# A change to a kernel

A Trainium2 kernel in raw Bass. Each change is traced through the code before it is run; then its result is given, and at the end why.

## The inputs

From the reference program:

~~~python
kernel_name = 'mk_decoder_preln_d2_seqx_r4_0ae1ba'
~~~

The reference program's inputs, by name, type and shape:

~~~text
x: float32 [2, 1024, 256]
ctx_1024: float32 [2, 77, 256]
mask_BxS2_bf0: bool [2, 77]
L0_attn_norm_w: float32 [256]
L0_attn_W_in: float32 [1024, 256]
L0_attn_conv_w: float32 [512, 1, 4]
L0_attn_conv_b: float32 [512]
L0_attn_W_x: float32 [192, 512]
L0_attn_W_dt: float32 [512, 64]
L0_attn_b_dt: float32 [512]
L0_attn_A_log: float32 [512, 64]
L0_attn_Dp: float32 [512]
L0_attn_W_out: float32 [256, 512]
L0_xattn_W_q: float32 [256, 256]
L0_xattn_W_k: float32 [256, 256]
L0_xattn_W_v: float32 [256, 256]
L0_xattn_W_o: float32 [256, 256]
L0_ffn_ln1_w: float32 [256]
L0_ffn_ln1_b: float32 [256]
L0_ffn_ln2_w: float32 [256]
L0_ffn_ln2_b: float32 [256]
L0_ffn_conv_w: float32 [256, 1, 3]
L0_ffn_attn_w: float32 [256, 768]
L0_ffn_proj_w: float32 [256, 256]
L0_ffn_router_w: float32 [256, 4]
L0_ffn_expert_wv: float32 [4, 256, 2048]
L0_ffn_expert_proj: float32 [4, 1024, 256]
L1_attn_w_qkv: float32 [768, 256]
L1_attn_w_proj: float32 [256, 256]
L1_attn_b_proj: float32 [256]
L1_xattn_W: float32 [256, 256]
L1_xattn_b: float32 [256]
L1_ffn_W1: float32 [1024, 256]
L1_ffn_b1: float32 [1024]
L1_ffn_W2: float32 [256, 1024]
L1_ffn_b2: float32 [256]
~~~

## The kernel

This version passes the check below. Parts that the changes do not touch are left out, as marked.

~~~python
from contextlib import ExitStack
import concourse.bass as bass
from concourse import mybir
F32 = mybir.dt.float32
BF16 = mybir.dt.bfloat16
I32 = mybir.dt.int32
ALU = mybir.AluOpType
ACT = mybir.ActivationFunctionType
AX = mybir.AxisListType
P = 128
B, T, D = 2, 1024, 256
N = B * T
C = D // P
W = 512
NCH = N // W
CPB = T // W
DI, DS, DC, DR = 512, 64, 4, 64
CI = DI // P
H, DK = 16, 16
S2 = 77
E_, FF = 4, 1024
TAPS = 3
EPS = 1e-5
EPS_F32 = 1.1920929e-07
NEG = -1e30
# ... lines 26 to 30 left out
    def __init__(self, sem):
        self.sem, self.base = sem, 0
    def at(self, k):
        return self.base + k
    def passed(self, k):
        self.base += k
class Core:
    def __init__(self, nc, ctx):
        self.nc, self.ctx, self.signals, self.names = nc, ctx, {}, 0
    def sb(self, name, shape, dt=F32, ctx=None):
        self.names += 1
        return (ctx or self.ctx).enter_context(self.nc.sbuf_tensor(f"{name}_{self.names}", shape, dt))
    def sig(self, name):
        if name not in self.signals:
            self.signals[name] = Signal(self.ctx.enter_context(self.nc.semaphore(name)))
        return self.signals[name]
# ... lines 47 to 58 left out
def norm(k, src, dst, centre=True, eps=EPS, weight=None, bias=None, loads=(), later=(), later_in=None, fills=()):
    nc, ps = k.nc, k.ps
# ... lines 61 to 65 left out
    with ExitStack() as ctx:
# ... lines 67 to 72 left out
        VAR = NCH
# ... lines 74 to 76 left out
        if loads:
            moved = k.sig("moved")
            @block.sync
            def _(sp):
                for to, source in loads:
                    sp.dma_start(to, source).then_inc(moved.sem, 16)
                for to, source in later:
                    sp.dma_start(to, source).then_inc(later_in.sem, 16)
                sp.wait_ge(moved.sem, moved.at(16 * len(loads)))
        @block.tensor
        def _(pe):
            if centre:
                for c in range(NCH):
# ... lines 90 to 92 left out
                    mm.then_inc(mean_ready.sem, 1)
            for c in range(NCH):
                pe.wait_ge(squared.sem, squared.at(c + 1))
                for b in range(C):
                    mm = pe.matmul(ps[:, VAR + c, :], k.inv[:, :], sq[:, c, b, :], start=(b == 0), stop=(b == C - 1))
                mm.then_inc(var_ready.sem, 1)
        @block.vector
        def _(dve):
# ... lines 101 to 105 left out
            for c in range(NCH):
                dve.wait_ge(var_ready.sem, var_ready.at(c + 1))
                dve.wait_ge(root_squared.sem, root_squared.at(c + 1))
                dve.scalar_tensor_tensor(rstd[:, c, :], ps[:, VAR + c, :], float(eps), r0sq[:, c, :],
                                         ALU.add, ALU.mult).then_inc(newton.sem, 1)
                dve.wait_ge(newton.sem, newton.at(c + 1))
                dve.tensor_scalar(rstd[:, c, :], rstd[:, c, :], -0.5, 1.5, ALU.mult, ALU.add).then_inc(corrected.sem, 1)
# ... lines 113 to 119 left out
        def _(act):
            def affine_chunk(c):
# ... lines 122 to 125 left out
                for b in range(C):
                    x = dst[:, b, c * W:(c + 1) * W]
                    act.activation(x, x, ACT.Identity, scale=weight[:, b:b + 1],
                                   bias=bias[:, b:b + 1] if bias is not None else 0.0).then_inc(normed.sem, 1)
# ... lines 130 to 133 left out
            for c in range(NCH):
                act.wait_ge(var_ready.sem, var_ready.at(c + 1))
                act.activation(r0[:, c, :], ps[:, VAR + c, :], ACT.Abs_reciprocal_sqrt,
                               bias=k.eps[:, 0:1] if eps == EPS else k.eps[:, 1:2]).then_inc(root_ready.sem, 1)
# ... lines 138 to 143 left out
        def _(pool):
            for n, (to, value) in enumerate(fills):
                pool.memset(to, value).then_inc(filled.sem, 1)
# ... lines 147 to 164 left out
    if loads:
        moved.passed(16 * len(loads))
    filled.passed(len(fills))
class Tile:
    def __init__(self, products, engine, take, rows=P, cols=W, then=None):
# ... lines 170 to 177 stand in the diff
    if pending:
        tiles = tiles + pending.tiles
    summed = k.sig("summed")
    taken = {"act": k.sig("taken_act"), "dve": k.sig("taken_dve")}
    followed, went_by = k.sig("followed"), k.sig("went_by")
    done = {"act": 0, "dve": 0}
    count = []
    for t in tiles:
        done[t.engine] += 1
        count.append(done[t.engine])
    with nc.Block() as block:
        @block.tensor
        def _(pe):
            for n, t in enumerate(tiles):
# ... lines 192 to 199 stand in the diff
                mm.then_inc(summed.sem, 1)
        def take_all(eng, name):
            for n, t in enumerate(tiles):
                if pending and name == "dve" and n == min(own, banks):
                    pending.normalise(eng)
                if t.engine == name:
                    eng.wait_ge(summed.sem, summed.at(n + 1))
                    t.take(eng, ps[0:t.rows, n % banks, 0:t.cols]).then_inc(taken[name].sem, 1)
# ... lines 208 to 214 left out
        def _(dve):
            for n, step in enumerate(beside):
# ... lines 217 to 220 left out
        if pending:
            @block.sync
            def _(sp):
                pending.fetch(sp)
    summed.passed(len(tiles))
    went_by.passed(len(beside))
    followed.passed(sum(1 for t in tiles if t.then))
    for name in taken:
# ... lines 229 to 236 stand in the diff
    return lambda eng, bank: eng.tensor_copy(dst, bank)
def steps(k, name, ops):
    chain = k.sig(name)
    with k.nc.Block() as block:
        def run(eng, mine):
            for n, (who, call) in enumerate(ops):
                if who == mine:
                    if n:
                        eng.wait_ge(chain.sem, chain.at(n))
                    call(eng).then_inc(chain.sem, 1)
            eng.wait_ge(chain.sem, chain.at(len(ops)))
        @block.vector
        def _(dve):
            run(dve, "dve")
        @block.scalar
        def _(act):
            run(act, "act")
        @block.gpsimd
        def _(pool):
            run(pool, "pool")
    chain.passed(len(ops))
# ... lines 258 to 272 left out
def mamba(k, a):
    X = k.X
    with ExitStack() as ctx:
        XN = k.sb("XN", [P, C, N], ctx=ctx)
# ... lines 277 to 281 left out
        A = k.sb("A", [P, CI, DS], ctx=ctx)
        rms_w = k.sb("rms_w", [P, C], ctx=ctx)
        norm(k, X, XN, loads=[(w_in[:], a["w_in"]), (w_x[:], a["w_x"]), (w_dt[:], a["w_dt"]), (w_out[:], a["w_out"]),
                              (vec[:], a["mamba_vec"]), (A[:], a["a_log"]), (rms_w[:], a["rms_w"])])
        add_into(k, X, XN)
        norm(k, XN, XN, centre=False, eps=EPS_F32, weight=rms_w)
# ... lines 288 to 291 left out
def mamba_batch(k, b, XN, w_in, w_x, w_dt, w_out, vec, A, diag, ctx):
    X = k.X
# ... lines 294 to 302 left out
    tiles = []
    for h in range(CPB):
        for m in range(C):
            prods = [(w_out[:, c, m * P:(m + 1) * P], du[:, c, h * W:(h + 1) * W]) for c in range(CI)]
# ... lines 307 to 309 left out
def scan_inputs(k, b, XN, w_in, w_x, w_dt, vec, A, diag, zs, u, delta, du, c_hm, c_lo, ctx):
    nc, ps = k.nc, k.ps
# ... lines 312 to 318 left out
    PAIRS, ROOM = len(LOG1P_PAIRS), 3
# ... lines 320 to 339 left out
        cols, part = slice(h * W, (h + 1) * W), slice(0, DVE_PART)
        x, e, p = delta[:, part, cols], e_[:, h, part, :], poly[:, part, :]
        n = h * SOFT_DVE
        for f, (_, b) in enumerate(LOG1P_PAIRS):
# ... lines 344 to 356 left out
        cols, part = slice(h * W, (h + 1) * W), slice(DVE_PART, CI)
# ... lines 358 to 367 left out
        for f, (_, b) in enumerate(LOG1P_PAIRS):
# ... lines 369 to 474 left out
                dve.wait_ge(summed.sem, summed.at(index["C", h, 0] + 1))
# ... lines 476 to 532 left out
def scan(k, b, A, delta, du, u, c_hm, c_lo, diag, zs, ctx):
    nc, ps = k.nc, k.ps
    UN = 4
# ... lines 536 to 549 left out
    ACC, DEC, CB = 0, 4, 7
# ... lines 551 to 572 left out
    with nc.Block() as block:
# ... lines 574 to 696 left out
        def _(pe):
# ... lines 698 to 714 left out
            def sum_states(q, i, j, part, weighed, summed):
                pe.wait_ge(weighed.sem, number(q, i, weighed.at(j + 3)))
                for c in part:
                    mm = pe.matmul(ps[:, ACC + c, :], k.ident[:, :], hc[:, j % 2, c, :], start=False, stop=False,
                                   skip_group_check=True)
                mm.then_inc(summed.sem, 1)
# ... lines 721 to 741 left out
    dbu_ready.passed(STATES)
    c_ready.passed(STATES)
    carried.passed(DS + 2)
    for s in (weighed_dve, weighed_pool, summed_dve, summed_pool):
# ... lines 746 to 797 stand in the diff
                    pe.wait_ge(weighed.sem, weighed.at(2 * s - 1))
# ... lines 799 to 806 stand in the diff
                    m = 2 * s + j // 2
                    mm = pe.matmul(ps[:, 2 * (m % 3) + j % 2, first:first + P], k.ident16[:], k.early_query[:],
# ... lines 809 to 821 stand in the diff
            scores(0)
            for s in range(NS):
                if s + 1 < NS:
                    scores(s + 1)
                sums(s)
# ... lines 827 to 833 stand in the diff
                act.activation(prob[0:krows, m % 4, :, first:W],
                               ps[0:krows, 2 * (m % 3):2 * (m % 3) + 2, first:W], ACT.Exp).then_inc(weighed.sem, 1)
        @block.vector
        def _(dve):
            for n in range(NG):
                dve.wait_ge(used.sem, used.at(ends[n]))
# ... lines 840 to 867 stand in the diff
    used.passed(NS)
# ... lines 869 to 930 stand in the diff
                    c, par = divmod(group, 2)
                    at = n * room
                    for j in range(STRIPS):
                        strip = slice(32 * j, 32 * j + 32)
                        mm = pe.matmul(ps[:, STRIPS * (f % 2) + j, at:at + m], qx[strip, par, c, t * P:(t + 1) * P],
                                       kx[strip, par, c, o:o + m], start=True, stop=True)
                        if not masked:
                            mm.then_inc(scored.sem, 1)
                    for j in range(STRIPS if masked else 0):
                        pe.matmul(ps[:, STRIPS * (f % 2) + j, at + m - P:at + m], k.ident16[:], k.late_key[:],
                                  start=False, stop=True, skip_group_check=True).then_inc(scored.sem, 1)
# ... lines 942 to 987 stand in the diff
    X = k.X
    with ExitStack() as ctx:
        XN = k.sb("XN", [P, C, N], ctx=ctx)
# ... lines 991 to 1017 stand in the diff
    with ExitStack() as ctx:
        H2 = k.sb("H2", [P, C, N], ctx=ctx)
        vec = k.sb("ffn_vec", [P, C, 4 + TAPS], ctx=ctx)
        with ExitStack() as c1:
            norm(k, X, H2, loads=[(vec[:], a["ffn_vec"])])
            HN = k.sb("HN", [P, C, N], ctx=c1)
            w = k.sb("w_attn", [P, C, 5 * D], ctx=c1)
            wo = k.sb("w_proj", [P, C, D], ctx=c1)
            rope = k.sb("rope", [P, 2, T], ctx=c1)
# ... lines 1027 to 1033 stand in the diff
                    pending = causal_batch(k, b, HN, H2, vec, w, wo, rope, qs[b], recip, pending, c2)
            project(k, [], pending=pending)
        experts(k, a, H2, vec)
def causal_batch(k, b, HN, H2, vec, w, wo, rope, q, recip, pending, ctx):
    kk = k.sb("kk", [P, C, T], ctx=ctx)
    v = k.sb("v", [P, T // P, D], ctx=ctx)
    with ExitStack() as c2:
        hc = k.sb("hc", [P, C, T], ctx=c2)
        turned = k.sb("turned_qk", [P, 2, C, T], ctx=c2)
        ops = []
        for c in range(C):
            x = HN[:, c, b * T:(b + 1) * T]
            ops.append(("dve", lambda e, c=c, x=x: e.tensor_scalar(hc[:, c, :], x, vec[:, c, 6:7], None, ALU.mult)))
# ... lines 1047 to 1049 left out
        steps(k, "chain", ops)
        tiles = []
        for h in range(CPB):
            cols = slice(h * W, (h + 1) * W)
            for n, (dst, table, into) in enumerate(((q, 0, None), (turned[:, 0], 1, q), (kk, 0, None),
                                                    (turned[:, 1], 1, kk))):
                for m in range(C):
                    prods = [(w[:, c, n * D + m * P:n * D + (m + 1) * P], hc[:, c, cols]) for c in range(C)]
                    x, y = dst[:, m, cols], into[:, m, cols] if into else None
                    tiles.append(Tile(prods, "dve", lambda e, bank, x=x, table=table, cols=cols:
                                      e.tensor_tensor(x, bank, rope[:, table, cols], ALU.mult),
                                      then=(lambda e, x=x, y=y: e.tensor_tensor(y, y, x, ALU.add)) if into else None))
            for t in range(4 * h, 4 * h + 4):
# ... lines 1063 to 1069 stand in the diff
    TT = N // P
    NT = TT + E_ - 1
    with ExitStack() as ctx:
        wv = k.sb("w_wv", [P, E_ * C * 2 * FF], ctx=ctx)
        wp = k.sb("w_down", [P, E_ * FT * D], ctx=ctx)
        HN = k.sb("HN", [P, C, N], ctx=ctx)
        rows = k.sb("rows", [P, TT, D], ctx=ctx)
        wr = k.sb("w_router", [P, C, E_], ctx=ctx)
        before = k.sb("before", [P, P], ctx=ctx)
# ... lines 1079 to 1083 left out
        norm(k, H2, HN, weight=vec[:, :, 2], bias=vec[:, :, 3],
             loads=[(wr[:], a["router"]), (before[:], a["before"]), (counts[:], a["tile_counts"]),
                    (xs, k.zeros[:].rearrange("p (a d) -> p a d", a=1).broadcast_to([P, NT, D]))],
             later=[(wv[:], a["expert_wv"]), (wp[:], a["expert_proj"])], later_in=weights_in)
# ... lines 1088 to 1093 left out
        with nc.Block() as block:
# ... lines 1095 to 1101 left out
            def _(pe):
                for h in range(NCH):
                    pe.wait_ge(gathered[h].sem, gathered[h].at(16 * W // P))
                    for t in range(W // P):
                        for c in range(C):
                            mm = pe.transpose(ps[:, 2 * h + c, t * P:(t + 1) * P],
                                              rows[:, h * (W // P) + t, c * P:(c + 1) * P], k.ident[:])
                    mm.then_inc(turned.sem, 1)
            @block.vector
            def _(dve):
                for h in range(NCH):
                    dve.wait_ge(turned.sem, turned.at(h + 1))
                    x = X[:, :, h * W:(h + 1) * W]
                    dve.tensor_tensor(x, x, ps[:, 2 * h:2 * h + 2, :], ALU.add).then_inc(added.sem, 1)
# ... lines 1116 to 1119 left out
def sort_tokens(k, X, H2, HN, wr, before, counts, rows, slot, expert):
    nc, ps = k.nc, k.ps
    TT = N // P
    NT = TT + E_ - 1
    with ExitStack() as ctx:
# ... lines 1125 to 1142 left out
        with nc.Block() as block:
            @block.tensor
            def _(pe):
# ... lines 1146 to 1149 left out
                mm.then_inc(logits_ready.sem, 1)
                def turn(g):
# ... lines 1152 to 1157 left out
                    mm.then_inc(turned.sem, 1)
# ... lines 1159 to 1165 left out
            def _(act):
                for g in range(TT // 2):
                    act.wait_ge(turned.sem, turned.at(g + 1))
                    act.activation(rows[:, 2 * g:2 * g + 2, :], ps[:, 2 + g % 6, :].rearrange("p (t d) -> p t d", t=2),
                                   ACT.Copy).then_inc(rows_in.sem, 1)
# ... lines 1171 to 1223 left out
    def __init__(self, i, c):
        self.i, self.c = i, c
    def times(self, per, extra=0):
# ... lines 1227 to 1232 left out
def run_tiles(k, wv, wp, rows, slot, expert, weights_in, NT, ctx):
    nc, ps = k.nc, k.ps
    FT = FF // P
# ... lines 1236 to 1247 left out
    pair, gated, hidden = k.sig("pair"), k.sig("gated"), k.sig("hidden")
    hid_turned, hid_copied, down = k.sig("hid_turned"), k.sig("hid_copied"), k.sig("down")
    y_copied = k.sig("y_copied")
    HID, OUT, XT = 4, 6, 7
# ... lines 1252 to 1391 left out
def linear(k, a):
    nc, ps, X = k.nc, k.ps, k.X
    with ExitStack() as ctx:
        XN = k.sb("XN", [P, C, N], ctx=ctx)
        w = k.sb("w_qkv", [P, C, 3 * D], ctx=ctx)
        wo = k.sb("w_lproj", [P, C, D], ctx=ctx)
        bias = k.sb("lbias", [P, C], ctx=ctx)
        same = k.sb("same_head", [P, P], ctx=ctx)
        norm(k, X, XN, loads=[(w[:], a["lin_qkv"]), (wo[:], a["lin_proj"]), (bias[:], a["lin_bias"]),
                              (same[:], a["same_head"])])
# ... lines 1402 to 1405 left out
        tiles = []
# ... lines 1407 to 1421 left out
        steps(k, "chain", [("dve", lambda e: e.memset(ones[:], 1.0))])
        tiles = []
# ... lines 1424 to 1434 left out
        recip = k.sb("recip", [P, 2, W], ctx=ctx)
        summed, root, root_sq = k.sig("lin_summed"), k.sig("lin_root"), k.sig("lin_root_sq")
        newton, attended = k.sig("lin_newton"), k.sig("lin_attended")
        projected, added = k.sig("lin_projected"), k.sig("lin_added")
        SUM, Z, OUT = 0, 2, 4
# ... lines 1440 to 1501 left out
def cross_one(k, a):
    nc, ps, X = k.nc, k.ps, k.X
    G = W // P
    with ExitStack() as ctx:
        XN = k.sb("XN", [P, C, N], ctx=ctx)
        w = k.sb("w_one", [P, C, D], ctx=ctx)
        bias = k.sb("one_bias", [P, C], ctx=ctx)
        cx = k.sb("cx", [P, C, B * S2], ctx=ctx)
# ... lines 1510 to 1512 left out
        steps(k, "chain", [("dve", lambda e: e.memset(ct[:], 0.0))])
        norm(k, X, XN, loads=[(w[:], a["one_w"]), (bias[:], a["one_bias"]), (cx[:], a["ctx"]),
                              (ct[0:S2, :, :], a["ctx_rows"])]
             + [(mask_in[:, b, :], a["mask"][b:b + 1, :].broadcast_to([P, S2])) for b in range(B)])
        yp = k.sb("yp", [P, C, B * S2], ctx=ctx)
        xp = k.sb("xp", [P, C, N], ctx=ctx)
        steps(k, "chain", [("dve", lambda e: e.tensor_copy(mask[:], mask_in[:])),
                           ("dve", lambda e: e.tensor_scalar(mask[:], mask[:], -3e38, 10.0, ALU.mult, ALU.mult))])
        tiles = []
# ... lines 1522 to 1532 left out
        tiles = []
# ... lines 1534 to 1544 left out
        steps(k, "chain", [("dve", lambda e: e.tensor_reduce(tflat, flat, AX.X, ALU.max)),
                           ("dve", lambda e: e.tensor_tensor(flat, flat, tb, ALU.subtract)),
                           ("act", lambda e: e.activation(flat, flat, ACT.Exp)),
                           ("dve", lambda e: e.tensor_reduce(tflat, flat, AX.X, ALU.add)),
                           ("dve", lambda e: e.reciprocal(tflat, tflat)),
                           ("dve", lambda e: e.tensor_tensor(flat, flat, tb, ALU.mult)),
                           ("dve", lambda e: e.memset(pt[:], 0.0))])
        turned, copied = k.sig("turned"), k.sig("pt_copied")
        with nc.Block() as block:
            @block.tensor
            def _(pe):
                for h in range(NCH):
                    for g in range(G):
                        mm = pe.transpose(ps[0:S2, h, g * P:(g + 1) * P], sc[:, h, g, :], k.ident[:])
                    mm.then_inc(turned.sem, 1)
            @block.scalar
            def _(act):
                for h in range(NCH):
                    act.wait_ge(turned.sem, turned.at(h + 1))
                    act.activation(pt[0:S2, h, :], ps[0:S2, h, :], ACT.Copy).then_inc(copied.sem, 1)
        turned.passed(NCH)
        copied.passed(NCH)
        tiles = []
# ... lines 1568 to 1579 left out
def feed_forward(k, a):
    X = k.X
    FT = FF // P
    with ExitStack() as ctx:
        XN = k.sb("XN", [P, C, N], ctx=ctx)
# ... lines 1585 to 1588 left out
        norm(k, X, XN, loads=[(w1[:], a["ff_w1"]), (w2[:], a["ff_w2"]), (b1[:], a["ff_b1"]), (b2[:], a["ff_b2"])])
        s = k.sb("tern_s", [P, 2], ctx=ctx)
        r = k.sb("tern_r", [P, 2], ctx=ctx)
        room = k.sb("tern_room", [P, C * FF], ctx=ctx)
        steps(k, "chain", [("dve", lambda e: e.tensor_reduce(s[:, 0:1], w1[:], AX.X, ALU.add, apply_absolute_value=True)),
                           ("dve", lambda e: e.tensor_reduce(s[:, 1:2], w2[:], AX.X, ALU.add, apply_absolute_value=True))])
        project(k, [Tile([(k.inv[:], s[:])], "dve", lambda e, bank: e.tensor_scalar(
            r[:], bank, D / (D * FF), 1e-8, ALU.mult, ALU.max), cols=2)])
        steps(k, "chain", [("dve", lambda e: e.reciprocal(r[:], r[:]))]
              + [("dve", step) for step in ternary_steps(w1[:], r[:, 0:1], room[:])])
        hid = k.sb("ff_hid", [P, FT, N], ctx=ctx)
        tiles = []
        for h in range(NCH):
            cols = slice(h * W, (h + 1) * W)
            for f in range(FT):
                prods = [(w1[:, c * FF + f * P:c * FF + (f + 1) * P], XN[:, c, cols]) for c in range(C)]
                tiles.append(Tile(prods, "act", lambda e, bank, f=f, cols=cols: e.activation(
                    hid[:, f, cols], bank, ACT.Gelu, bias=b1[:, f:f + 1])))
        project(k, tiles, beside=ternary_steps(w2[:], r[:, 1:2], room[:]))
        tiles = []
        for h in range(NCH):
            cols = slice(h * W, (h + 1) * W)
            for m in range(C):
                prods = [(w2[:, f * D + m * P:f * D + (m + 1) * P], hid[:, f, cols]) for f in range(FT)]
# ... lines 1613 to 1616 left out
def build(nc, a, out, stages=None):
    ctx = ExitStack()
    with ctx:
        k = Core(nc, ctx)
        k.ps = ctx.enter_context(nc.psum_tensor("ps", [P, 8, W], F32))
        k.X = k.sb("X", [P, C, N])
        k.ident = k.sb("ident", [P, P])
# ... lines 1624 to 1626 left out
        k.roots = k.sb("roots", [P, len(LOG1P_PAIRS)])
        k.c_rows = nc.dram_tensor("c_rows", (B, DS, T), F32).ap()
        k.b_rows = nc.dram_tensor("b_rows", (B, DS, T), F32).ap()
        k.ident16 = k.sb("ident16", [P, P], BF16)
# ... lines 1631 to 1637 stand in the diff
        with ExitStack() as setup:
            masks = k.sb("masks", [P, 2, P], ctx=setup)
            load(k, [(k.X[:], a["x"]), (k.ident[:], a["ident"]), (masks[:], a["masks"]), (k.heads[:], a["heads"])])
            steps(k, "chain", [
# ... lines 1642 to 1645 left out
            ] + [
                ("dve", lambda e, f=f, a=a: e.memset(k.roots[:, f:f + 1], a)) for f, (a, _) in enumerate(LOG1P_PAIRS)
            ] + [
                ("dve", lambda e: e.tensor_copy(k.ident16[:], k.ident[:])),
# ... lines 1650 to 1668 left out
def lay_out(i):
# ... lines 1670 to 1684 left out
    late = np.where(np.arange(P)[None, :] > np.arange(P)[:, None], NEG, 0.0).astype(np.float32)
# ... lines 1686 to 1741 left out
~~~

## The check

Each version is built for the chip and then run in the instruction-level simulator with its race detector on. The run must end, and the outputs must be finite and agree with the reference within bounds. A version can fail by a data race, a semaphore race, a deadlock, NaN or inf, wrong values, a read of memory that it has not written, or a refusal by the build. The simulator fills memory that was never written with NaN and refuses most reads of bytes that still belong to an earlier tile. The race detector takes semaphore waits and drains, with what follows from them, as order. Queue order serves between TensorE's matmuls and transposes, except in the row-tile case below; on another engine it does not order a compute instruction's write after an earlier compute instruction's read, whatever the distance. It also counts as data races, when nothing orders them, two engines on one PSUM bank and 32-partition quadrant, reads included; two matmuls from different row tiles of one tiling mode into one bank and quadrant; and two Pool instructions in which different Q7 cores both read or both write the same 16 partitions, the cores being counted from each operand's start partition. A wait on an engine's compute instruction covers its earlier compute instructions. Most reads of SBUF or PSUM bytes last written under another tensor's name are refused, padding included.

## Change 1, to the kernel above

~~~diff
--- before.py
+++ after.py
@@ -170,8 +170,9 @@
         self.products, self.engine, self.take, self.rows, self.cols = products, engine, take, rows, cols
         self.then = then
 class Pending:
-    def __init__(self, fetch, normalise, tiles, attended):
-        self.fetch, self.normalise, self.tiles, self.attended = fetch, normalise, tiles, attended
+    def __init__(self, fetch, normalise, tiles, needs, attended, pairs, fetches):
+        self.fetch, self.normalise, self.tiles, self.needs = fetch, normalise, tiles, needs
+        self.attended, self.pairs, self.fetches = attended, pairs, fetches
 def project(k, tiles, banks=8, pending=None, beside=()):
     nc, ps = k.nc, k.ps
     own = len(tiles)
@@ -192,8 +193,8 @@
                 if n >= banks:
                     old = tiles[n - banks]
                     pe.wait_ge(taken[old.engine].sem, taken[old.engine].at(count[n - banks]))
-                if n == own:
-                    pe.wait_ge(pending.attended.sem, pending.attended.at(2 * CPB * C))
+                if n >= own:
+                    pe.wait_ge(pending.attended.sem, pending.attended.at(2 * pending.needs[n - own]))
                 for i, (lhs, rhs) in enumerate(t.products):
                     mm = pe.matmul(ps[0:t.rows, n % banks, 0:t.cols], lhs, rhs, start=(i == 0),
                                    stop=(i == len(t.products) - 1))
@@ -229,8 +230,9 @@
         taken[name].passed(done[name])
     if pending:
         k.sig("fetched").passed(32)
-        k.sig("fetched_pool").passed(32 * (CPB * C - 1))
-        k.sig("attended").passed(2 * CPB * C)
+        for signal, n in pending.fetches:
+            signal.passed(32 * n)
+        k.sig("attended").passed(2 * pending.pairs)
 def copy_to(dst, func=ACT.Copy, scale=1.0):
     return lambda eng, bank: eng.activation(dst, bank, func, scale=scale)
 def dve_copy_to(dst):
@@ -746,52 +748,63 @@
         s.passed(STATES + 2)
     y_ready.passed(CPB)
     gated.passed(CPB * CI)
-def attention(k, q, kk, v, nk, causal, recip, wo, out, ctx):
+class Job:
+    def __init__(self, q, kk, v, out):
+        self.q, self.kk, self.v, self.out = q, kk, v, out
+def attention(k, jobs, nk, causal, recip, lag, wo, ctx):
     nc, ps = k.nc, k.ps
     KT = (nk + P - 1) // P
-    QT = T // P
     GROUPS = H // 4
     OSB = 4
     krows = min(P, nk)
-    qx = k.sb("qx", [P, 2, C, T], ctx=ctx)
-    kx = k.sb("kx", [P, 2, C, nk], ctx=ctx)
-    vh = k.sb("vh", [P, GROUPS, 4, KT, 2 * DK], ctx=ctx)
+    for job in jobs:
+        job.qx = k.sb("qx", [P, 2, C, T], ctx=ctx)
+        job.kx = k.sb("kx", [P, 2, C, nk], ctx=ctx)
+        job.vh = k.sb("vh", [P, GROUPS, 4, KT, 2 * DK], ctx=ctx)
     prob = k.sb("prob", [P, 4, 2, W], ctx=ctx)
-    maxima(k, q, kk, v, nk, causal, qx, kx, vh, prob, ctx)
+    maxima(k, jobs, nk, causal, prob, ctx)
     score, weighed, used, copied = k.sig("score"), k.sig("weighed"), k.sig("used"), k.sig("copied")
     stored = [k.sig(f"o_stored{n}") for n in range(OSB)]
     fetched, attended = k.sig("fetched"), k.sig("attended")
-    fetched_pool = k.sig("fetched_pool")
-    def fetch_sums(queue, here, qc, c):
+    SLOTS = recip.shape[1]
+    fetched_pool = [k.sig(f"fetched_pool{n}") for n in range(SLOTS)]
+    PAIRS = len(jobs) * CPB * C
+    places = [(e, qc, c) for e in range(len(jobs)) for qc in range(CPB) for c in range(C)]
+    def fetch_sums(queue, here, pair):
+        e, qc, c = places[pair]
         cols = slice(qc * W, (qc + 1) * W)
-        parts = k.o_rows[c, :, :, cols].rearrange("(j w) r t -> w j r t", w=2)
-        queue.dma_start(q[:, c, cols], parts[0]).then_inc(here.sem, 16)
-        queue.dma_start(recip[:, c, :], parts[1]).then_inc(here.sem, 16)
-    def normalise(dve, qc, c):
-        x = q[:, c, qc * W:(qc + 1) * W]
-        n = qc * C + c
-        if n < CPB * C - 1:
-            dve.wait_ge(fetched_pool.sem, fetched_pool.at(32 * (n + 1)))
+        parts = k.o_rows[e, c, :, :, cols].rearrange("(j w) r t -> w j r t", w=2)
+        queue.dma_start(jobs[e].q[:, c, cols], parts[0]).then_inc(here.sem, 16)
+        queue.dma_start(recip[:, pair % SLOTS, :], parts[1]).then_inc(here.sem, 16)
+    def normalise(dve, pair):
+        e, qc, c = places[pair]
+        x, inverse = jobs[e].q[:, c, qc * W:(qc + 1) * W], recip[:, pair % SLOTS, :]
+        if pair < PAIRS - 1:
+            here = fetched_pool[pair % SLOTS]
+            dve.wait_ge(here.sem, here.at(32 * (pair // SLOTS + 1)))
         else:
             dve.wait_ge(fetched.sem, fetched.at(32))
-        dve.reciprocal(recip[:, c, :], recip[:, c, :]).then_inc(attended.sem, 1)
-        dve.wait_ge(attended.sem, attended.at(2 * n + 1))
-        dve.tensor_tensor(x, x, recip[:, c, :], ALU.mult).then_inc(attended.sem, 1)
+        dve.reciprocal(inverse, inverse).then_inc(attended.sem, 1)
+        dve.wait_ge(attended.sem, attended.at(2 * pair + 1))
+        dve.tensor_tensor(x, x, inverse, ALU.mult).then_inc(attended.sem, 1)
     steps_of, ends = [], []
-    for qc in range(CPB):
-        tiles = range(min(KT, (qc + 1) * W // P) if causal else KT)
-        for group in range(GROUPS):
-            for t in tiles:
-                steps_of.append((qc, group, t, max(0, t * P - qc * W) if causal else 0, t == 0, t == tiles[-1]))
-            ends.append(len(steps_of))
+    for job in jobs:
+        for qc in range(CPB):
+            tiles = range(min(KT, (qc + 1) * W // P) if causal else KT)
+            for group in range(GROUPS):
+                for t in tiles:
+                    steps_of.append((job, qc, group, t, max(0, t * P - qc * W) if causal else 0, t == 0,
+                                     t == tiles[-1]))
+                ends.append(len(steps_of))
     NS, NG = len(steps_of), len(ends)
+    in_time = [(n - lag) // 2 for n in range(NG) if n % 2 == 1 and n >= lag]
     with ExitStack() as c2:
         osb = k.sb("osb", [P, OSB, W], ctx=c2)
         block = c2.enter_context(nc.Block())
         @block.tensor
         def _(pe):
             def scores(s):
-                qc, group, t, first, _, _ = steps_of[s]
+                job, qc, group, t, first, _, _ = steps_of[s]
                 diag = causal and t * P >= qc * W
                 c, par = divmod(group, 2)
                 if s:
@@ -799,8 +812,8 @@
                 for j in range(4):
                     m = 2 * s + j // 2
                     rows = slice(32 * j, 32 * j + 32)
-                    mm = pe.matmul(ps[0:krows, 2 * (m % 3) + j % 2, first:W], kx[rows, par, c, t * P:t * P + krows],
-                                   qx[rows, par, c, qc * W + first:(qc + 1) * W], start=True, stop=True)
+                    mm = pe.matmul(ps[0:krows, 2 * (m % 3) + j % 2, first:W], job.kx[rows, par, c, t * P:t * P + krows],
+                                   job.qx[rows, par, c, qc * W + first:(qc + 1) * W], start=True, stop=True)
                     if not diag:
                         mm.then_inc(score.sem, 1)
                 for j in range(4 if diag else 0):
@@ -809,13 +822,13 @@
                                    start=False, stop=True, skip_group_check=True)
                     mm.then_inc(score.sem, 1)
             def sums(s):
-                qc, group, t, first, opens, closes = steps_of[s]
+                job, qc, group, t, first, opens, closes = steps_of[s]
                 n = ends.index(next(e for e in ends if e > s))
                 pe.wait_ge(weighed.sem, weighed.at(2 * s + 2))
                 if opens and n >= 2:
                     pe.wait_ge(copied.sem, copied.at(n - 1))
                 for j in range(4):
-                    mm = pe.matmul(ps[32 * j:32 * j + 32, 6 + n % 2, first:W], vh[:, group, j, t, :],
+                    mm = pe.matmul(ps[32 * j:32 * j + 32, 6 + n % 2, first:W], job.vh[:, group, j, t, :],
                                    prob[:, (2 * s + j // 2) % 4, j % 2, first:W],
                                    start=opens, stop=closes, skip_group_check=True)
                 mm.then_inc(used.sem, 1)
@@ -827,7 +840,7 @@
         @block.scalar
         def _(act):
             for m in range(2 * NS):
-                first = steps_of[m // 2][3]
+                first = steps_of[m // 2][4]
                 act.wait_ge(score.sem, score.at(2 * m + 2))
                 if m >= 4:
                     act.wait_ge(used.sem, used.at(m // 2 - 1))
@@ -840,28 +853,26 @@
                 if n >= OSB:
                     dve.wait_ge(stored[n % OSB].sem, stored[n % OSB].at(16 * (n // OSB)))
                 dve.tensor_copy(osb[:, n % OSB, :], ps[:, 6 + n % 2, :]).then_inc(copied.sem, 1)
-                if n % 2 and n >= 3:
-                    normalise(dve, *divmod(n // 2 - 1, C))
+                if n % 2 == 1 and n >= lag:
+                    normalise(dve, (n - lag) // 2)
         @block.gpsimd
         def _(pool):
-            for pair in range(NG // 2 - 1):
-                pool.wait_ge(copied.sem, copied.at(2 * pair + 3))
+            for pair in range(PAIRS - 1):
                 for n in (2 * pair, 2 * pair + 1):
                     pool.wait_ge(stored[n % OSB].sem, stored[n % OSB].at(16 * (n // OSB + 1)))
-                if pair >= C:
-                    pool.wait_ge(attended.sem, attended.at(2 * (pair - C + 1)))
-                fetch_sums(pool, fetched_pool, *divmod(pair, C))
+                if pair >= SLOTS:
+                    pool.wait_ge(attended.sem, attended.at(2 * (pair - SLOTS + 1)))
+                fetch_sums(pool, fetched_pool[pair % SLOTS], pair)
         @block.sync
         def _(sp):
             for n in range(NG):
-                qc, group = divmod(n, GROUPS)
                 sp.wait_ge(copied.sem, copied.at(n + 1))
-                c, par = divmod(group, 2)
-                sp.dma_start(k.o_rows[c, :, par * DK:(par + 1) * DK, qc * W:(qc + 1) * W], osb[:, n % OSB, :])\
-                  .then_inc(stored[n % OSB].sem, 16)
+                c, par = divmod(n % GROUPS, 2)
+                qc = n // GROUPS % CPB
+                sp.dma_start(k.o_rows[n // GROUPS // CPB, c, :, par * DK:(par + 1) * DK, qc * W:(qc + 1) * W],
+                             osb[:, n % OSB, :]).then_inc(stored[n % OSB].sem, 16)
             for s in range(OSB):
                 sp.wait_ge(stored[s].sem, stored[s].at(16 * NG // OSB))
-            sp.wait_ge(attended.sem, attended.at(2 * (NG // 2 - 1)))
         c2.pop_all().close()
     score.passed(4 * NS)
     weighed.passed(2 * NS)
@@ -869,62 +880,74 @@
     copied.passed(NG)
     for s in stored:
         s.passed(16 * NG // OSB)
-    last = CPB * C - 1
-    tiles = []
-    for m in range(C):
+    late = range(in_time[-1] + 1 if in_time else 0, PAIRS)
+    def normalise_late(dve):
+        for pair in late:
+            normalise(dve, pair)
+    tiles, needs = [], []
+    for e, job in enumerate(jobs):
         for h in range(CPB):
-            prods = [(wo[:, c, m * P:(m + 1) * P], q[:, c, h * W:(h + 1) * W]) for c in range(C)]
-            tiles.append(Tile(prods, "dve", add_bank(out[:, m, h * W:(h + 1) * W])))
-    return Pending(lambda sp: fetch_sums(sp, fetched, *divmod(last, C)), lambda dve: normalise(dve, *divmod(last, C)),
-                   tiles, attended)
-def maxima(k, q, kk, v, nk, causal, qx, kx, vh, prob, ctx):
+            for m in range(C):
+                prods = [(wo[:, c, m * P:(m + 1) * P], job.q[:, c, h * W:(h + 1) * W]) for c in range(C)]
+                tiles.append(Tile(prods, "dve", add_bank(job.out[:, m, h * W:(h + 1) * W])))
+                needs.append((e * CPB + h + 1) * C)
+    fetches = [(fetched_pool[s], len(range(s, PAIRS - 1, SLOTS))) for s in range(SLOTS)]
+    return Pending(lambda sp: fetch_sums(sp, fetched, PAIRS - 1), normalise_late, tiles, needs, attended, PAIRS,
+                   fetches)
+def maxima(k, jobs, nk, causal, prob, ctx):
     nc, ps = k.nc, k.ps
-    QT = T // P
+    TILES = T // P
     STRIPS = 4
     q_masked, k_masked, v_spread = k.sig("q_masked"), k.sig("k_masked"), k.sig("v_spread")
     scored, maxed, turned, copied = k.sig("scored"), k.sig("maxed"), k.sig("turned"), k.sig("max_copied")
     joined, max_in = k.sig("max_joined"), k.sig("max_in")
-    WIDE = [t for t in range(QT) if (t + 1) * P > W] if causal else []
-    first_wide = WIDE[0] if WIDE else QT
+    WIDE = [t for t in range(TILES) if (t + 1) * P > W] if causal else []
+    first_wide = WIDE[0] if WIDE else TILES
+    NJ = len(jobs)
     fills = []
-    for t in range(QT):
-        n = (t + 1) * P if causal else nk
-        for o in range(0, n, W):
-            m = min(W, n - o)
-            per = 4 if m <= W // 4 else 2 if m <= W // 2 else 1
-            for g in range(0, 4, per):
-                fills.append((t, o, m, W // per, range(g, g + per), causal and o + m == n))
+    for e in range(NJ):
+        for t in range(TILES):
+            n = (t + 1) * P if causal else nk
+            for o in range(0, n, W):
+                m = min(W, n - o)
+                per = 4 if m <= W // 4 else 2 if m <= W // 2 else 1
+                for g in range(0, 4, per):
+                    fills.append((e, t, o, m, W // per, range(g, g + per), causal and o + m == n))
     NF = len(fills)
-    scores_to = [STRIPS * sum(len(groups) for _, _, _, _, groups, _ in fills[:f + 1]) for f in range(NF)]
+    scores_to = [STRIPS * sum(len(groups) for _, _, _, _, _, groups, _ in fills[:f + 1]) for f in range(NF)]
     with ExitStack() as c2:
-        negmax = k.sb("negmax", [P, QT, H], ctx=c2)
-        far = k.sb("negmax_far", [P, QT, H], ctx=c2)
-        rows = k.sb("max_rows", [H, T], ctx=c2)
+        negmax = k.sb("negmax", [P, NJ, TILES, H], ctx=c2)
+        far = k.sb("negmax_far", [P, NJ, TILES, H], ctx=c2)
+        rows = k.sb("max_rows", [H, NJ, T], ctx=c2)
         block = c2.enter_context(nc.Block())
         @block.scalar
         def _(act):
-            act.activation(qx[:, 0], q, ACT.Copy, scale=k.heads[:, 0:1]).then_inc(q_masked.sem, 1)
-            act.activation(kx[:, 0], kk, ACT.Identity, scale=k.heads[:, 2:3],
-                           bias=k.heads[:, 4:5]).then_inc(k_masked.sem, 1)
+            for job in jobs:
+                act.activation(job.qx[:, 0], job.q, ACT.Copy, scale=k.heads[:, 0:1]).then_inc(q_masked.sem, 1)
+                act.activation(job.kx[:, 0], job.kk, ACT.Identity, scale=k.heads[:, 2:3],
+                               bias=k.heads[:, 4:5]).then_inc(k_masked.sem, 1)
         @block.gpsimd
         def _(pool):
-            pool.wait_ge(q_masked.sem, q_masked.at(2))
-            pool.wait_ge(k_masked.sem, k_masked.at(2))
-            pool.memset(vh[:], 1.0).then_inc(v_spread.sem, 1)
-            pool.wait_ge(v_spread.sem, v_spread.at(1))
-            for group in range(H // 4):
-                c, par = divmod(group, 2)
-                pool.tensor_copy(vh[:, group, :, :, 0:DK],
-                                 v[:].rearrange("p t (c j r d) -> p c r j t d", c=C, j=4, r=2)[:, c, par])\
-                    .then_inc(v_spread.sem, 1)
+            pool.wait_ge(q_masked.sem, q_masked.at(2 * NJ))
+            pool.wait_ge(k_masked.sem, k_masked.at(2 * NJ))
+            for e, job in enumerate(jobs):
+                pool.memset(job.vh[:], 1.0).then_inc(v_spread.sem, 1)
+                pool.wait_ge(v_spread.sem, v_spread.at(5 * e + 1))
+                for group in range(H // 4):
+                    c, par = divmod(group, 2)
+                    pool.tensor_copy(job.vh[:, group, :, :, 0:DK],
+                                     job.v[:].rearrange("p t (c j r d) -> p c r j t d", c=C, j=4, r=2)[:, c, par])\
+                        .then_inc(v_spread.sem, 1)
             if nk < P:
-                pool.wait_ge(v_spread.sem, v_spread.at(H // 4 + 1))
+                pool.wait_ge(v_spread.sem, v_spread.at(5 * NJ))
                 pool.memset(prob[64:P, :, :, :], 0.0).then_inc(v_spread.sem, 1)
         @block.tensor
         def _(pe):
-            pe.wait_ge(q_masked.sem, q_masked.at(2))
-            pe.wait_ge(k_masked.sem, k_masked.at(2))
-            for f, (t, o, m, room, groups, masked) in enumerate(fills):
+            for f, (e, t, o, m, room, groups, masked) in enumerate(fills):
+                qx, kx = jobs[e].qx, jobs[e].kx
+                if (t, o, groups[0]) == (0, 0, 0):
+                    pe.wait_ge(q_masked.sem, q_masked.at(2 * e + 2))
+                    pe.wait_ge(k_masked.sem, k_masked.at(2 * e + 2))
                 if f >= 2:
                     pe.wait_ge(maxed.sem, maxed.at(f - 1))
                 for n, group in enumerate(groups):
@@ -942,46 +965,51 @@
             pe.wait_ge(maxed.sem, maxed.at(NF))
             if WIDE:
                 pe.wait_ge(joined.sem, joined.at(1))
-            for t in range(QT):
-                mm = pe.transpose(ps[0:H, t // 4, t % 4 * P:(t % 4 + 1) * P], negmax[:, t, :], k.ident[:])
+            for n in range(NJ * TILES):
+                mm = pe.transpose(ps[0:H, n // 4, n % 4 * P:(n % 4 + 1) * P], negmax[:, n // TILES, n % TILES, :],
+                                  k.ident[:])
             mm.then_inc(turned.sem, 1)
         @block.vector
         def _(dve):
-            dve.tensor_scalar(qx[:, 1], q, k.heads[:, 1:2], None, ALU.mult).then_inc(q_masked.sem, 1)
-            dve.tensor_scalar(kx[:, 1], kk, k.heads[:, 3:4], k.heads[:, 5:6], ALU.mult, ALU.add)\
-               .then_inc(k_masked.sem, 1)
-            for f, (t, o, m, room, groups, _) in enumerate(fills):
+            for job in jobs:
+                dve.tensor_scalar(job.qx[:, 1], job.q, k.heads[:, 1:2], None, ALU.mult).then_inc(q_masked.sem, 1)
+                dve.tensor_scalar(job.kx[:, 1], job.kk, k.heads[:, 3:4], k.heads[:, 5:6], ALU.mult, ALU.add)\
+                   .then_inc(k_masked.sem, 1)
+            for f, (e, t, o, m, room, groups, _) in enumerate(fills):
                 per = len(groups)
                 banks = ps[:, STRIPS * (f % 2):STRIPS * (f % 2) + STRIPS, 0:per * room]\
                     .rearrange("p j (g n) -> p j g n", g=per)
-                to = (far if o else negmax)[:, t, :].rearrange("p (g j) -> p j g", j=STRIPS)
+                to = (far if o else negmax)[:, e, t, :].rearrange("p (g j) -> p j g", j=STRIPS)
                 dve.wait_ge(scored.sem, scored.at(scores_to[f]))
                 dve.tensor_reduce(to[:, :, groups[0]:groups[0] + per], banks[:, :, :, 0:m], AX.X, ALU.max,
                                   negate=True).then_inc(maxed.sem, 1)
             if WIDE:
                 dve.wait_ge(maxed.sem, maxed.at(NF))
-                dve.tensor_tensor(negmax[:, first_wide:QT, :], negmax[:, first_wide:QT, :], far[:, first_wide:QT, :],
-                                  ALU.min).then_inc(joined.sem, 1)
+                near = negmax[:, :, first_wide:TILES, :]
+                dve.tensor_tensor(near, near, far[:, :, first_wide:TILES, :], ALU.min).then_inc(joined.sem, 1)
             dve.wait_ge(turned.sem, turned.at(1))
-            dve.tensor_copy(rows[:], ps[0:H, 0:CPB, :].rearrange("p a b -> p (a b)")).then_inc(copied.sem, 1)
+            dve.tensor_copy(rows[:].rearrange("p e t -> p (e t)"),
+                            ps[0:H, 0:NJ * CPB, :].rearrange("p a b -> p (a b)")).then_inc(copied.sem, 1)
         @block.sync
         def _(sp):
             sp.wait_ge(copied.sem, copied.at(1))
-            for group in range(H // 4):
-                c, par = divmod(group, 2)
-                first = 16 * (1 - par)
-                sp.dma_start(qx[first:P:32, par, c, :], rows[4 * group:4 * group + 4, :]).then_inc(max_in.sem, 16)
-            sp.wait_ge(max_in.sem, max_in.at(16 * H // 4))
+            for e, job in enumerate(jobs):
+                for group in range(H // 4):
+                    c, par = divmod(group, 2)
+                    first = 16 * (1 - par)
+                    sp.dma_start(job.qx[first:P:32, par, c, :], rows[4 * group:4 * group + 4, e, :])\
+                      .then_inc(max_in.sem, 16)
+            sp.wait_ge(max_in.sem, max_in.at(16 * NJ * H // 4))
         c2.pop_all().close()
-    q_masked.passed(2)
-    k_masked.passed(2)
-    v_spread.passed(H // 4 + 1 + (1 if nk < P else 0))
+    q_masked.passed(2 * NJ)
+    k_masked.passed(2 * NJ)
+    v_spread.passed(NJ * (H // 4 + 1) + (1 if nk < P else 0))
     scored.passed(scores_to[-1])
     maxed.passed(NF)
     joined.passed(1 if WIDE else 0)
     turned.passed(1)
     copied.passed(1)
-    max_in.passed(16 * H // 4)
+    max_in.passed(16 * NJ * H // 4)
 def add_bank(x):
     return lambda eng, bank: eng.tensor_tensor(x, x, bank, ALU.add)
 def cross(k, a):
@@ -991,27 +1019,25 @@
         w = [k.sb(n, [P, C, D], ctx=ctx) for n in ("wq", "wk", "wv", "wo")]
         cx = k.sb("cx", [P, C, B * S2], ctx=ctx)
         norm(k, X, XN, loads=[(cx[:], a["ctx"])] + [(t[:], a["cross_" + n]) for t, n in zip(w, "qkvo")])
-        qs = [k.sb("q", [P, C, T], ctx=ctx) for b in range(B)]
-        recip = k.sb("recip", [P, C, W], ctx=ctx)
-        pending = None
+        recip = k.sb("recip", [P, B * CPB * C, W], ctx=ctx)
+        jobs, tiles = [], []
         for b in range(B):
-            q = qs[b]
-            with ExitStack() as c2:
-                kk = k.sb("kk", [P, C, S2], ctx=c2)
-                v = k.sb("v", [P, 1, D], ctx=c2)
-                steps(k, "chain", [("dve", lambda e: e.memset(v[:], 0.0))])
-                tiles = []
-                for m in range(C):
-                    cols = slice(m * P, (m + 1) * P)
-                    for h in range(CPB):
-                        prods = [(w[0][:, c, cols], XN[:, c, b * T + h * W:b * T + (h + 1) * W]) for c in range(C)]
-                        tiles.append(Tile(prods, "act", copy_to(q[:, m, h * W:(h + 1) * W])))
-                    prods = [(w[1][:, c, cols], cx[:, c, b * S2:(b + 1) * S2]) for c in range(C)]
-                    tiles.append(Tile(prods, "dve", dve_copy_to(kk[:, m, :]), cols=S2))
-                prods = [(cx[:, c, b * S2:(b + 1) * S2], w[2][:, c, :]) for c in range(C)]
-                tiles.append(Tile(prods, "dve", dve_copy_to(v[0:S2, 0, :]), rows=S2, cols=D))
-                project(k, tiles, pending=pending)
-                pending = attention(k, q[:], kk[:], v, S2, False, recip, w[3], X[:, :, b * T:(b + 1) * T], c2)
+            kk = k.sb("kk", [P, C, S2], ctx=ctx)
+            v = k.sb("v", [P, 1, D], ctx=ctx)
+            jobs.append(Job(k.sb("q", [P, C, T], ctx=ctx)[:], kk[:], v, X[:, :, b * T:(b + 1) * T]))
+        steps(k, "chain", [("dve", lambda e, job=job: e.memset(job.v[:], 0.0)) for job in jobs])
+        for b, job in enumerate(jobs):
+            for m in range(C):
+                cols = slice(m * P, (m + 1) * P)
+                for h in range(CPB):
+                    prods = [(w[0][:, c, cols], XN[:, c, b * T + h * W:b * T + (h + 1) * W]) for c in range(C)]
+                    tiles.append(Tile(prods, "act", copy_to(job.q[:, m, h * W:(h + 1) * W])))
+                prods = [(w[1][:, c, cols], cx[:, c, b * S2:(b + 1) * S2]) for c in range(C)]
+                tiles.append(Tile(prods, "dve", dve_copy_to(job.kk[:, m, :]), cols=S2))
+            prods = [(cx[:, c, b * S2:(b + 1) * S2], w[2][:, c, :]) for c in range(C)]
+            tiles.append(Tile(prods, "dve", dve_copy_to(job.v[0:S2, 0, :]), rows=S2, cols=D))
+        project(k, tiles)
+        pending = attention(k, jobs, S2, False, recip, 9, w[3], ctx)
         project(k, [], pending=pending)
 def decoder(k, a):
     X = k.X
@@ -1027,7 +1053,7 @@
             norm(k, H2, HN, weight=vec[:, :, 0], bias=vec[:, :, 1],
                  loads=[(w[:], a["ffn_attn"]), (wo[:], a["ffn_proj"]), (rope[:], a["rope"])])
             qs = [k.sb("q", [P, C, T], ctx=c1) for b in range(B)]
-            recip = k.sb("recip", [P, C, W], ctx=c1)
+            recip = k.sb("recip", [P, 2, W], ctx=c1)
             pending = None
             for b in range(B):
                 with ExitStack() as c2:
@@ -1063,7 +1089,7 @@
                 prods = [(hc[:, c, t * P:(t + 1) * P], w[:, c, 4 * D:5 * D]) for c in range(C)]
                 tiles.append(Tile(prods, "act", copy_to(v[:, t, :]), cols=D))
         project(k, tiles, pending=pending)
-    return attention(k, q[:], kk[:], v, T, True, recip, wo, H2[:, :, b * T:(b + 1) * T], ctx)
+    return attention(k, [Job(q[:], kk[:], v, H2[:, :, b * T:(b + 1) * T])], T, True, recip, 3, wo, ctx)
 def experts(k, a, H2, vec):
     nc, ps, X = k.nc, k.ps, k.X
     FT = FF // P
@@ -1631,7 +1657,7 @@
         k.late_key = k.sb("late_key", [P, P], BF16)
         k.early_query = k.sb("early_query", [P, P], BF16)
         k.heads = k.sb("heads", [P, 6])
-        k.o_rows = nc.dram_tensor("o_rows", (C, 8, 2 * DK, T), F32).ap()
+        k.o_rows = nc.dram_tensor("o_rows", (B, C, 8, 2 * DK, T), F32).ap()
         k.zeros = k.sb("zeros", [P, D])
         k.xs = nc.dram_tensor("xs", (N + (E_ - 1) * P, D), F32).ap()
         k.ys = nc.dram_tensor("ys", (N + (E_ - 1) * P, D), F32).ap()
~~~

### Trace

1. The hunks in order.
 - `Pending` gains `needs`, `pairs`, `fetches`.
 - `project` waits on `attended` per tile and passes several fetch signals.
 - `attention` takes `jobs` and `lag`. allocates `qx`, `kx`, `vh` per job and one `fetched_pool{n}` per `recip` slot, and indexes `o_rows` by job. Pool loses its `copied` wait, and SP loses its final `attended` wait.
 - The output tiles become job, half, m order.
 - `maxima` loops over jobs on ACT, DVE, Pool, PE and SP. `q_masked`/`k_masked` count to `2 * NJ`, and `v_spread` to `5 * NJ`.
 - `cross` builds two jobs with an 8-slot `recip` and lag 9.
 - `decoder` keeps one job, 2 slots and lag 3.
 - `o_rows` gains a leading B.

2. Are the `project` waits right? Cross calls with own = 0 and 8 pending tiles. `needs[n - own]` is 2,2,4,4,6,6,8,8, so PE waits for `attended` at 4,4,8,8,12,12,16,16. Pairs run (e, qc, c), so 4 increments complete both c of job 0, half 0. Tile n=0 reads exactly those two c blocks. With pending None, `tiles` equals own, so `n >= own` never holds. Decoder batch 1 has 2*(8+4) = 24 own tiles, and tiles 24..27 wait for 4,4,8,8. The counts agree.

3. Fetches in cross. NG = 16 and PAIRS = 8, with SLOTS = 8. `in_time` takes n = 9, 11, 13, 15, giving pairs 0..3, and `late` is 4..7. Pool fetches pairs 0..6, each on its own slot signal, waiting for `stored` of n = 2*pair and 2*pair+1. For pair 6 that is n = 12, 13, both at 16*4. DVE's copy n+4 waits for the earlier store, so a store semaphore has one DMA in flight. `pair >= SLOTS` never holds, and no slot is reused. `fetches` gives 1 for slots 0..6 and 0 for slot 7. Pair 7 goes on `fetched` from SP. The counts match the 32 consumed on each slot.

4. Fetches in decoder. NG = 8 and PAIRS = 4, with SLOTS = 2. `in_time` is pairs 0,1,2 at n = 3,5,7; `late` is pair 3. Pool's pair 2 uses slot 0 and waits for `attended` 2, meaning pair 0 is normalised. DVE at n=7 waits for `fetched_pool0` at 64. The pool pairs are 0,1,2, so slot 0 gets 64 and slot 1 gets 32, as `fetches` says.
 The removed SP `attended` wait raises a question: may SP's later fetch of pair 3 overwrite slot 1 while pair 1 still uses it? SP waited for `copied.at(n + 1)` up to 8. DVE's copy 7 follows `normalise` of pair 1 at n=5, and a wait on a compute instruction covers its engine's earlier compute ones. Pair 2 uses slot 0 and another q block. No conflict arises.

5. The removed Pool `copied` wait: its fetch reads `o_rows` bytes whose two stores it has awaited, and writes `q`, which inside this block only DVE's `normalise` touches after the fetch signal. The ordering remains. `normalise_late` awaits each fetch of pairs 4..6 in cross before any use, and `osb` is covered by the `stored` waits.

6. Space in cross, roughly, per partition: X 16, XN 16, w 8, cx 1.2, recip 16, q 16, kk and v 3, qx 32, kx 2.4, vh 4, prob 16, maxima temporaries 10 KiB. That is near 141 KiB plus constants, far below about 208 KiB.

7. `maxima` masking, one job: ACT adds 1 to `q_masked` for `job.qx[:, 0]` and DVE adds 1 for `job.qx[:, 1]`. PE in decoder waits for `q_masked.at(2)` with 2 increments in all, so both must have landed. That case is sound.

8. `maxima` masking, cross, NJ = 2. ACT's order is qx0 par 0 (`q_masked`+1), kx0 par 0 (`k_masked`+1), qx1 par 0 (`q_masked`+1), kx1 par 0 (`k_masked`+1). DVE issues the same sequence for par 1. Four increments per semaphore come from two engines. PE's first fill is (e=0, t=0, o=0, groups 0..3), and it executes `pe.wait_ge(q_masked.sem, q_masked.at(2 * e + 2))`, which is at 2.
 Which increments can meet 2? The intended ones are ACT job 0 plus DVE job 0. ACT job 0 plus ACT job 1 also gives 2, and so does DVE job 0 plus DVE job 1.

9. Does anything hold ACT's job 1 behind DVE's job 0? The printed ACT body has only the `for job in jobs` loop with two activations and no wait. The DVE loop likewise has no wait before its four `tensor_scalar` calls. The engines are unsynchronised except by semaphores. The second wait, `k_masked.at(2)`, can likewise be met by ACT alone. Thus PE may pass both with neither `jobs[0].qx[:, 1]` nor `jobs[0].kx[:, 1]` written, although group 1 (par = 1) of the first fill reads them. In the mirror case DVE runs ahead and par 0 is unwritten. A likely timeline: an fp32 `tensor_scalar` over 2048 elements in SBUF runs in a 2x mode, near 1.2 µs, against about 1.9 µs or more for the ACT operation. DVE may finish job 0 and job 1 of `q_masked` while ACT's qx0 has only just ended. No line repairs the ambiguity.

10. Does e=1 close anything? Its wait is at 4, the full total, but it comes after the eight fills of job 0. Pool waits for `2 * NJ`, also the total. Only the e=0 wait is ambiguous.

11. The rest of `maxima`. Cross has 16 fills of m=77, room 128, per 4; bank sets alternate 0..3 and 4..7 with `maxed.at(f - 1)`. Transposes n=0..15 go to banks 0..3, after `maxed.at(NF)`. DVE copies `ps[0:16, 0:4, :]`, 2048 values, into `rows` of 2*1024. `v_spread` for job 1 waits for 6, after 5 from job 0, all from Pool. The `prob` memset waits for 10. The total passed is 2*5+1 = 11, which matches. SP's 8 DMAs wait for 128, the full sum.

12. Weighing: every other change closes, including recip slot reuse and the fetch counts. The one fault is the partial wait on a semaphore with two incrementing engines in cross. It is structural on every schedule as a wait that different increments can meet. The unordered qx/kx read by PE is its consequence, and NaN or wrong values would need an unlucky timing. The forecast is a semaphore race reported at `q_masked`, with a data race on `qx` as the next candidate.

Verdict before the run: it fails with a semaphore race (chance of passing: 6 in 100).

### Result

The version failed with a semaphore race.

~~~text
SemaphoreRace: PE (I-5269) waits for semaphore $155 q_masked >= 2, which can be met by Activation (I-5244) (incremented it to 1), DVE (I-5561) (incremented it to 2) and also by DVE (I-5561) (incremented it to 2), DVE (I-5563) (incremented it to 4): on hardware the wait may pass after either.
~~~

## Trying a fix

Steps 8 and 9 name this fault: PE's `q_masked.at(2 * e + 2)` at job 0 is the wait for 2, which DVE's I-5561 and I-5563 or Activation's I-5244 can help meet. `k_masked` has the same slip. Waiting for the full `2 * NJ` mends both without new semaphores.

~~~diff
--- before.py
+++ after.py
@@ -944,9 +944,8 @@
         @block.tensor
         def _(pe):
+            pe.wait_ge(q_masked.sem, q_masked.at(2 * NJ))
+            pe.wait_ge(k_masked.sem, k_masked.at(2 * NJ))
             for f, (e, t, o, m, room, groups, masked) in enumerate(fills):
                 qx, kx = jobs[e].qx, jobs[e].kx
-                if (t, o, groups[0]) == (0, 0, 0):
-                    pe.wait_ge(q_masked.sem, q_masked.at(2 * e + 2))
-                    pe.wait_ge(k_masked.sem, k_masked.at(2 * e + 2))
                 if f >= 2:
                     pe.wait_ge(maxed.sem, maxed.at(f - 1))
~~~

In cross each semaphore gets exactly four increments, two from ACT and two from DVE, so a wait for 4 needs all of them and covers every masked block. Decoder keeps its wait for 2. Neither masking loop waits for PE, so no cycle arises, and counts passed and space stay the same. The remaining risk is a fault that the first message hid, such as one in the fetches of pairs 4 to 6; the recounted waits cover those. Chance of passing: 88 in 100.

The patched version passed the check.

The run confirms that full-total waits satisfy the check in `cross` and leave `decoder` passing; it was not run on a chip. The fault is cured with more order than needed: PE's job 0 scores now wait for job 1's masking too. That gives up the staggered start that `2 * e + 2` sought. Part of it was limited already, since DVE's first `tensor_reduce` follows both its masking passes and PE's third fill waits for `maxed`.

## Why change 1 failed

An increment that a wait does not count is safe if it is ordered after the wait or after the increments that the wait counted. Job 1's increment is ordered after job 0's on its own engine, but after neither PE's wait nor the other engine's job 0 increment.

Before the change, each call had two increments per semaphore and waited for both, so nothing uncounted remained.

The Trainium skill's architecture page says that engines run in parallel and synchronise only through semaphores. A chip could therefore pass both old waits while one half of job 0's `qx` and `kx` is unwritten, and PE would read stale bytes.

The trace in hindsight. The forecast was right, and steps 8 and 9 decided it.

Step 9's timeline, "DVE may finish job 0 and job 1 of `q_masked` while ACT's qx0 has only just ended", was a guess. By its own figures DVE needs about 2.4 µs for the two qx operations against "about 1.9 µs or more" for ACT's one, and the message has Activation's increment reach 1 first. The finding does not rest on it.

Recounted and holding: about 140.8 KiB for the items listed in step 6, fetch counts 1 for slots 0 to 6 and 0 for slot 7, 24 own tiles in decoder, and 11 for `v_spread`.

The patched version passes with recip slots, fetch counts and `needs` untouched, which supports the closures in steps 2 to 5. Step 12's "data race on `qx`" candidate was not reported and goes with the same repair.

To carry over. When a block that two engines signal through one semaphore is extended to several jobs, check each wait below the full total: if one engine's increments for later jobs can supply the count, the wait no longer proves that the other engine has finished the first job.
